# A change to a kernel

A Trainium2 kernel in Tile. Each change is traced through the code before it is run; then its result is given, and at the end why.

## The inputs

From the reference program:

~~~python
kernel_name = 'mk_gnn_resnorm_d1_gnn_r8_2c994b'
~~~

The reference program's inputs, by name, type and shape:

~~~text
x: float32 [6250, 64]
src: int32 [206250]
dst: int32 [206250]
edge_attr_64: float32 [206250, 64]
L0_gnn_u: float32 [1, 16]
L0_gnn_W1a: float32 [128, 128]
L0_gnn_b1a: float32 [128]
L0_gnn_W1b: float32 [64, 128]
L0_gnn_b1b: float32 [64]
L0_gnn_W2a: float32 [128, 128]
L0_gnn_b2a: float32 [128]
L0_gnn_W2b: float32 [64, 128]
L0_gnn_b2b: float32 [64]
L0_gnn_Wr: float32 [64, 128]
L0_gnn_br: float32 [64]
~~~

## The kernel

This version passes the check below. Parts that the changes do not touch are left out, as marked.

~~~python
from contextlib import ExitStack
import concourse.bass as bass
import concourse.tile as tile
from concourse import mybir
from concourse._compat import with_exitstack
from concourse.masks import make_identity
F32 = mybir.dt.float32
BF16 = mybir.dt.bfloat16
I32 = mybir.dt.int32
U16 = mybir.dt.uint16
AF = mybir.ActivationFunctionType
ALU = mybir.AluOpType
PSUM = bass.MemoryType.PSUM
DRAM = bass.MemoryType.DRAM
P = 128
EPS = 1e-5
GRP = 52
SUB = 4
RUNS = 4
RED = 8
@with_exitstack
def general_path(
# ... lines 23 to 39 left out
):
    nc = tc.nc
    N, D = x.shape
    H = w1aT.shape[1]
    E = src.shape[0]
    NT = E // P
    NB = N // P + 1
    assert E % P == 0 and N % P != 0 and 2 * D == P and H == P
    NS = -(-(NT + NB) // (RUNS * RED)) * RUNS * RED
    RUN = NS // RUNS
    NPAD = NS - NT
    W = D + 2
    const = ctx.enter_context(tc.tile_pool(name="const", bufs=1))
    dram = ctx.enter_context(tc.tile_pool(name="dram", bufs=1, space=DRAM))
    rows = dram.tile([P * NS, W], F32, name="rows")
    sums = dram.tile([P * NS, D + 1], F32, name="sums")
    by_edge = ctx.enter_context(ExitStack())
    ep = by_edge.enter_context(tc.tile_pool(name="edge", bufs=1))
    src_i = ep.tile([P, NT], I32, name="src_i")
    nc.sync.dma_start(src_i, src.rearrange("(p t) -> p t", p=P))
    dst_i = ep.tile([P, NT], I32, name="dst_i")
    nc.scalar.dma_start(dst_i, dst.rearrange("(p t) -> p t", p=P))
    ident = const.tile([P, P], F32, name="ident")
    make_identity(nc, ident)
    iota_i = const.tile([P, P], I32, name="iota_i")
    nc.gpsimd.iota(iota_i, pattern=[[1, P]], base=0, channel_multiplier=0)
    iota = const.tile([P, P], F32, name="iota")
    nc.vector.tensor_copy(iota, iota_i)
    diff_i = const.tile([P, P], I32, name="diff_i")
    nc.gpsimd.iota(diff_i, pattern=[[1, P]], base=0, channel_multiplier=-1)
    before = const.tile([P, P], F32, name="before")
    nc.vector.tensor_scalar(before, diff_i, 0.0, None, op0=ALU.is_gt)
    ones = const.tile([P, P], F32, name="ones")
    nc.vector.memset(ones, 1.0)
    part_i = const.tile([P, 1], I32, name="part_i")
    nc.gpsimd.iota(part_i, pattern=[[0, 1]], base=0, channel_multiplier=NS)
    q = ep.tile([P, NPAD], F32, name="q")
    nc.gpsimd.iota(q, pattern=[[P, NPAD]], base=0, channel_multiplier=1, allow_small_or_imprecise_dtypes=True)
    t_f = ep.tile([P, NS], F32, name="t_f")
    nc.gpsimd.iota(t_f, pattern=[[1, NS]], base=0, channel_multiplier=0, allow_small_or_imprecise_dtypes=True)
    padrow = const.tile([P, W], F32, name="padrow")
    nc.vector.memset(padrow, 0.0)
    nc.vector.memset(padrow[:, D + 1 : D + 2], -1.0)
    eps = const.tile([P, 1], F32, name="eps")
    nc.vector.memset(eps, EPS)
    def load(ap, name):
        t = const.tile(list(ap.shape), F32, name=name)
        nc.scalar.dma_start(t, ap)
        return t
    def column(ap, name):
        t = const.tile([ap.shape[0], 1], F32, name=name)
        nc.scalar.dma_start(t, ap.rearrange("(p o) -> p o", o=1))
        return t
    def row(ap, name):
        t = const.tile([P, ap.shape[0]], F32, name=name)
        nc.scalar.dma_start(t, bass.AP(tensor=ap.tensor, offset=ap.offset, ap=[[0, P], [1, ap.shape[0]]]))
        return t
# ... lines 97 to 102 left out
    ahead = 2
    assert NT % GRP == 0 and GRP % SUB == 0
    mp = by_edge.enter_context(tc.tile_pool(name="msg", bufs=ahead + 1))
    edge_v = edge.rearrange("(p t) f -> p t f", p=P)
    msgs = {}
    def loads(g):
        msg = mp.tile([P, GRP, 2 * D], F32, name="msg")
        msgs[g] = msg
        nc.sync.dma_start(msg[:, :, D:], edge_v[:, g * GRP : (g + 1) * GRP, :])
        for k in range(GRP):
            t = g * GRP + k
            nc.gpsimd.indirect_dma_start(
                out=msg[:, k, :D],
                out_offset=None,
                in_=x,
                in_offset=bass.IndirectOffsetOnAxis(ap=dst_i[:, t : t + 1], axis=0),
            )
    for g in range(min(ahead, ngrp)):
        loads(g)
    hi = ep.tile([P, NT], BF16, name="hi")
    aux = ep.tile([P, NT, 2], F32, name="aux")
    rowidx = ep.tile([P, NT], I32, name="rowidx")
    padidx = ep.tile([P, NPAD], I32, name="padidx")
    keep = const.tile([P, NS], F32, name="keep")
    lastidx = const.tile([P, NB], I32, name="lastidx")
    cross = const.tile([P, RUNS - 1, NB], F32, name="cross")
    running = [const.tile([P, NB], F32, name=f"running{i}") for i in range(2)]
    def to_rows(idx, slot_i, n, pool):
        a = pool.tile([P, n], I32, name="slot_lo")
        nc.vector.tensor_scalar(a, slot_i, P - 1, None, op0=ALU.bitwise_and)
        b = pool.tile([P, n], I32, name="slot_hi")
        nc.vector.tensor_scalar(b, slot_i, 7, None, op0=ALU.arith_shift_right)
        nc.vector.scalar_tensor_tensor(idx, a, float(NS), b, op0=ALU.mult, op1=ALU.add)
    with tc.tile_pool(name="sort", bufs=1) as sp, tc.tile_pool(name="sort_ps", bufs=1, space=PSUM) as spp:
        tmp_i = sp.tile([P, NT], I32, name="tmp_i")
        nc.vector.tensor_scalar(tmp_i, src_i, 7, None, op0=ALU.arith_shift_right)
        nc.vector.tensor_copy(hi, tmp_i)
        lo_i = sp.tile([P, NT], I32, name="lo_i")
# ... lines 141 to 143 left out
        cnt = sp.tile([P, NB], F32, name="cnt")
        mask0 = sp.tile([P, NT], BF16, name="mask0")
# ... lines 146 to 149 left out
        ps = spp.tile([P, 2, NB], F32, name="cnt_ps")
        nc.tensor.matmul(ps[:, 0, :], before, cnt, start=True, stop=True)
        nc.tensor.matmul(ps[:, 1, :], ones, cnt, start=True, stop=True)
        total = sp.tile([P, NB], F32, name="total")
        nc.vector.tensor_copy(total, ps[:, 1, :])
        tiles_i = sp.tile([P, NB], I32, name="tiles_i")
        nc.vector.tensor_scalar(tiles_i, total, 1.0, float(P - 1), op0=ALU.max, op1=ALU.add)
        tiles_s = sp.tile([P, NB], I32, name="tiles_s")
        nc.vector.tensor_scalar(tiles_s, tiles_i, 7, None, op0=ALU.arith_shift_right)
        tiles = sp.tile([P, NB], F32, name="tiles")
        nc.vector.tensor_copy(tiles, tiles_s)
        ends = sp.tile([P, NB], F32, name="ends")
        nc.vector.tensor_tensor_scan(ends, ones[:, :NB], tiles, 0.0, op0=ALU.mult, op1=ALU.add)
        starts = sp.tile([P, NB], F32, name="starts")
# ... lines 164 to 166 left out
        last = sp.tile([P, NB], F32, name="last")
        nc.vector.tensor_scalar(last, ends, -1.0, None, op0=ALU.add)
        part_f = sp.tile([P, 1], F32, name="part_f")
        nc.vector.tensor_copy(part_f, part_i)
        nc.vector.tensor_scalar(lastidx, last, part_f, None, op0=ALU.add)
        pads = sp.tile([P, NB], F32, name="pads")
        nc.vector.scalar_tensor_tensor(pads, tiles, float(P), total, op0=ALU.mult, op1=ALU.subtract)
        padend = sp.tile([P, NB], F32, name="padend")
        nc.vector.tensor_tensor_scan(padend, ones[:, :NB], pads, 0.0, op0=ALU.mult, op1=ALU.add)
        padstart = sp.tile([P, NB], F32, name="padstart")
        nc.vector.tensor_sub(padstart, padend, pads)
        pslot = sp.tile([P, NPAD], F32, name="pslot")
        nc.vector.tensor_copy(pslot, q)
        pedge = sp.tile([P, NPAD], F32, name="pedge")
# ... lines 181 to 185 left out
        pslot_i = sp.tile([P, NPAD], I32, name="pslot_i")
# ... lines 187 to 200 left out
    CH = min(8, ngrp)
    with (
        tc.tile_pool(name="slot", bufs=2) as slp,
        tc.tile_pool(name="slot1", bufs=1) as slp1,
        tc.tile_pool(name="orow", bufs=2) as op,
        tc.tile_pool(name="ew", bufs=3) as ew,
        tc.tile_pool(name="eps", bufs=2, space=PSUM) as eps_p,
    ):
        one16 = slp1.tile([P, CH * GRP], U16, name="one16")
        nc.vector.memset(one16, 1)
        state = {"i": 0}
        def slots(c0, c1):
            n = c1 - c0
            was, now = running[state["i"]], running[1 - state["i"]]
            state["i"] = 1 - state["i"]
            slot = slp1.tile([P, n], F32, name="slot", padded_shape=[P, CH * GRP])
            for b in range(NB):
                mask = slp.tile([P, n], U16, name="mask", padded_shape=[P, CH * GRP])
                nc.vector.tensor_scalar(mask, hi[:, c0:c1], float(b), None, op0=ALU.is_equal)
                scan = slp.tile([P, n], F32, name="scan", padded_shape=[P, CH * GRP])
                nc.vector.tensor_tensor_scan(
                    scan, one16[:, :n], mask, was[:, b : b + 1], op0=ALU.mult, op1=ALU.add
                )
                if b == 0:
                    nc.vector.tensor_copy(slot, scan)
                else:
                    nc.vector.copy_predicated(slot, mask, scan)
                if c1 < NT:
                    nc.scalar.copy(now[:, b : b + 1], scan[:, n - 1 : n])
            slot_i = slp1.tile([P, n], I32, name="slot_i", padded_shape=[P, CH * GRP])
            nc.vector.tensor_copy(slot_i, slot)
            to_rows(rowidx[:, c0:c1], slot_i, n, slp1)
        def scatter(idx, data):
            s = nc.gpsimd.indirect_dma_start(
                out=rows,
                out_offset=bass.IndirectOffsetOnAxis(ap=idx, axis=0),
                in_=data,
                in_offset=None,
            )
            tc.declare_no_dep(s.ins, group="slots", reason="each slot is written once")
            tc.add_to_no_dep_group("slots", s.ins)
        def edges(g):
            msg = msgs.pop(g)
            orow = op.tile([P, GRP, W], F32, name="orow")
            nc.scalar.copy(orow[:, :, D:], aux[:, g * GRP : (g + 1) * GRP, :])
            for k0 in range(0, GRP, SUB):
                tr = eps_p.tile([P, SUB * P], F32, name="tr")
                for j in range(SUB):
                    nc.tensor.transpose(tr[:, j * P : (j + 1) * P], msg[:, k0 + j, :], ident)
                mT = ew.tile([P, SUB * P], F32, name="mT")
                nc.vector.tensor_copy(mT, tr)
                p1 = eps_p.tile([P, SUB * P], F32, name="p1")
                nc.tensor.matmul(p1, w1a_t, mT, start=True, stop=True)
                h1 = ew.tile([P, SUB * P], F32, name="h1")
                nc.scalar.activation(h1, p1, AF.Relu, bias=b1a_t)
                p2 = eps_p.tile([P, SUB, D], F32, name="p2")
# ... lines 257 to 281 left out
    NF = N // P
    REM = N - NF * P
    np_ = ctx.enter_context(tc.tile_pool(name="node", bufs=1))
    zin = np_.tile([P, NB, 2 * D], F32, name="zin")
# ... lines 286 to 288 left out
    agg = np_.tile([P, NB, D + 1], F32, name="agg")
    ends_at = np_.tile([P, RUNS, D + 1], F32, name="ends_at")
    rows_v = rows.rearrange("(p r t) f -> p r t f", p=P, r=RUNS)
    sums_v = sums.rearrange("(p r t) f -> p r t f", p=P, r=RUNS)
    with (
        tc.tile_pool(name="rd", bufs=3) as rp,
        tc.tile_pool(name="rd_ps", bufs=6, space=PSUM) as rpp,
    ):
        was = None
        for t0 in range(0, RUN, RED):
            rt = rp.tile([P, RUNS, RED, W], F32, name="rt")
            nc.sync.dma_start(rt, rows_v[:, :, t0 : t0 + RED, :])
            oh = rp.tile([P, RUNS, RED, P], F32, name="oh")
# ... lines 302 to 307 left out
            acc = rp.tile([P, RUNS, RED, D + 1], F32, name="acc")
            for j in range(RED):
                ps = rpp.tile([P, RUNS, D + 1], F32, name="sum_ps")
# ... lines 311 to 324 left out
    with (
        tc.tile_pool(name="node1", bufs=1) as n1,
        tc.tile_pool(name="nw", bufs=3) as nw,
        tc.tile_pool(name="nw_ps", bufs=2, space=PSUM) as nps,
    ):
# ... lines 330 to 336 left out
        for r in range(RUNS - 1):
            part = n1.tile([P, NB, D + 1], F32, name="part")
# ... lines 339 to 345 left out
        xb = n1.tile([P, NB, D], F32, name="xb")
        nc.vector.tensor_add(xb, zin[:, :, :D], br_t[:, None, :].to_broadcast([P, NB, D]))
        rc = n1.tile([P, NB], F32, name="rc")
        y = n1.tile([P, NB, D], F32, name="y")
        mv = n1.tile([P, NB, 2], F32, name="mv")
        for b0 in range(0, NB, SUB):
            n = min(SUB, NB - b0)
            bs = slice(b0, b0 + n)
            nc.vector.tensor_scalar(rc[:, bs], agg[:, bs, D], 1.0, None, op0=ALU.max)
            nc.vector.reciprocal(rc[:, bs], rc[:, bs])
            nc.vector.tensor_tensor(
                zin[:, bs, D:], agg[:, bs, :D], rc[:, bs, None].to_broadcast([P, n, D]), op=ALU.mult
            )
            tr = nps.tile([P, SUB * P], F32, name="ntr")
            for j in range(n):
                nc.tensor.transpose(tr[:, j * P : (j + 1) * P], zin[:, b0 + j, :], ident)
            zT = nw.tile([P, SUB * P], F32, name="zT")
            nc.vector.tensor_copy(zT[:, : n * P], tr[:, : n * P])
            p1 = nps.tile([P, SUB * P], F32, name="np1")
            nc.tensor.matmul(p1[:, : n * P], w2a_t, zT[:, : n * P], start=True, stop=True)
            z1 = nw.tile([P, SUB * P], F32, name="z1")
            nc.scalar.activation(z1[:, : n * P], p1[:, : n * P], AF.Relu, bias=b2a_t)
            p2 = nps.tile([D, SUB * P], F32, name="np2")
            nc.tensor.matmul(p2[:, : n * P], w2b_t, z1[:, : n * P], start=True, stop=True)
            z2 = nw.tile([D, SUB * P], F32, name="z2")
            nc.scalar.activation(z2[:, : n * P], p2[:, : n * P], AF.Identity, bias=b2b_t)
            p3 = nps.tile([P, SUB, D], F32, name="np3")
# ... lines 373 to 377 left out
            st = nw.tile([P, SUB, 6], F32, name="st")
# ... lines 379 to 381 left out
        rstd = n1.tile([P, NB], F32, name="rstd")
# ... lines 383 to 390 left out
NG = 13
WIN = 64
STEP = 77
EPOCHS = (82, 17, 14, 7, 4)
HEAD = 325
FULL = (4, 8, 12, 16, 18)
BIG = 2.0**20
LATE = 4
BUFS = 3
RD = 6
SUMS, TILES = 3, 14
SEG = 25
PRE = 6
ROWS, EDGES, READS = 6, 4, 9
SPREAD = 4.8
EARLY = 14
CLEAR = 4
FAR = -1000.0
def order_of(ngr):
    return [i * STEP % ngr for i in range(ngr)]
# ... lines 411 to 433 left out
):
    nc = tc.nc
    D, N = xT.shape
    H = w1aT.shape[1]
    NT = srcT.shape[1]
    E = NT * P
    NB = N // P + 1
    NGR = NT // NG
    REM = N - (NB - 1) * P
    NE = len(EPOCHS)
    W = H + 2
    BLK = NG
    HALF = -(-NB // 2)
    T = BLK + 1
    order = order_of(NGR)
    assert NT % NG == 0 and NGR == sum(EPOCHS) and HEAD % BLK == 0 and sorted(order) == list(range(NGR))
    class Epoch:
        pass
    class Step:
        def __init__(self, epoch, at, lo, hi):
            self.epoch, self.at, self.lo, self.hi = epoch, at, lo, hi
    def by_bin(of_bin, of_rest):
        return [of_bin] * (NB - 1) + [of_rest]
    def edges_of(b, n):
        nodes = min(N, (b + 1) * P) - b * P
        mean = n * BLK * P * nodes * (1 / N - 1 / E)
        return nodes, mean, SPREAD * mean**0.5
    def low_of(b, n):
        _, mean, dev = edges_of(b, n)
        return max(0, int(mean - dev)) // P
    epochs, at_blk = [], 0
    for e, n in enumerate(EPOCHS):
        ep_ = Epoch()
        ep_.first, ep_.end = at_blk, at_blk + n
        at_blk += n
        taken = order[ep_.first : ep_.end]
        def top_of(b):
            nodes, mean, dev = edges_of(b, n)
            own = [
                min((g + 1) * N / NGR, b * P + nodes) - max(g * N / NGR, b * P)
                for g in taken
            ]
            own = sum(v for v in own if v > 0)
            rest = E % N if b == NB - 1 and NGR - 1 in taken else 0
            return -(-int(mean + own + rest + dev + 2 * SPREAD) // P)
        ep_.cap = by_bin(max(top_of(b) for b in range(NB - 1)), top_of(NB - 1))
        ep_.low = by_bin(low_of(0, n), low_of(NB - 1, n))
        ep_.steps, lo = [], by_bin(0, 0)
# ... lines 482 to 490 left out
    PADT = max(c - l for ep_ in epochs[:BUFS] for c, l in zip(ep_.cap, ep_.low))
    STRIDE = max(epochs[0].cap) * P
    for e, ep_ in enumerate(epochs[BUFS:]):
        assert all(a >= b for a, b in zip(epochs[e % BUFS].cap, ep_.cap))
    const = ctx.enter_context(tc.tile_pool(name="fconst", bufs=1))
    dram = ctx.enter_context(tc.tile_pool(name="fdram", bufs=1, space=DRAM))
    buffers = [dram.tile([NB * STRIDE, W], F32, name=f"rows{i}") for i in range(BUFS)]
    for e, ep_ in enumerate(epochs):
        ep_.rows = buffers[e % BUFS]
    relt = dram.tile([NGR, NG * P], BF16, name="relt")
    ytab = dram.tile([NB * P, H], F32, name="ytab")
    by_edge = ctx.enter_context(ExitStack())
    ep = by_edge.enter_context(tc.tile_pool(name="fedge", bufs=1))
    base_i = const.tile([1, NGR], I32, name="base_i")
    nc.sync.dma_start(base_i, first.rearrange("(o g) -> o g", o=1))
    at_i = const.tile([NGR, 1], I32, name="at_i")
    nc.sync.dma_start(at_i, first.rearrange("(g o) -> g o", o=1))
    rt_all = ep.tile([P, READS, RD * W], F32, name="rt")
    rts = [rt_all[:, i, :].rearrange("p (t f) -> p t f", f=W) for i in range(READS)]
    def lent(i, n):
        return rt_all.rearrange("p i f -> p (i f)")[:, i : i + n]
    src_i = lent(0, NT).bitcast(I32)
    nc.sync.dma_start(src_i[:, :HEAD], srcT[:, :HEAD])
    def load(ap, name):
        t = const.tile(list(ap.shape), F32, name=name)
        nc.sync.dma_start(t, ap)
        return t
    def column(ap, name):
        t = const.tile([ap.shape[0], 1], F32, name=name)
        nc.sync.dma_start(t, ap.rearrange("(p o) -> p o", o=1))
        return t
    w1x_t = const.tile([D + 1, H], F32, name="w1x_t")
    nc.scalar.dma_start(w1x_t[:D, :], w1aT[:D])
    nc.scalar.dma_start(w1x_t[D:, :], b1a.rearrange("(o p) -> o p", o=1))
    zT = const.tile([P, NB * P], F32, name="zT")
# ... lines 526 to 528 left out
    MV = 4
    mv = [const.tile([P, H], F32, name=f"mv{i}") for i in range(MV)]
# ... lines 531 to 534 left out
    iota_i = const.tile([P, P], I32, name="iota_i")
    nc.gpsimd.iota(iota_i, pattern=[[1, P]], base=0, channel_multiplier=0)
    diff_i = const.tile([P, P], I32, name="diff_i")
    nc.gpsimd.iota(diff_i, pattern=[[1, P]], base=0, channel_multiplier=-1)
    eye_b = const.tile([P, P], F32, name="eye_b")
    nc.vector.tensor_scalar(eye_b, diff_i, 0.0, BIG, op0=ALU.is_equal, op1=ALU.mult)
    ones = const.tile([P, P], F32, name="ones")
    nc.vector.memset(ones, 1.0)
    part_i = const.tile([P, 1], I32, name="part_i")
    nc.gpsimd.iota(part_i, pattern=[[0, 1]], base=0, channel_multiplier=1)
    part_f = const.tile([P, 1], F32, name="part_f")
    nc.vector.tensor_copy(part_f, part_i)
    for e, ep_ in enumerate(epochs):
        ep_.tot = const.tile([P, 2 * HALF], F32, name=f"tot{e}")
    win_i = const.tile([1, NGR], I32, name="win_i")
    nc.vector.tensor_scalar(win_i, base_i, float(N - WIN), None, op0=ALU.min)
    at_f = const.tile([NGR, 1], F32, name="at_f")
    nc.vector.tensor_scalar(at_f, at_i, float(N - WIN), None, op0=ALU.min)
    hi = ep.tile([P, NT], BF16, name="hi")
    lo = ep.tile([P, NT], BF16, name="lo")
    rowidx = ep.tile([P, NT], I32, name="rowidx")
    def bins(c0, c1):
        tmp_i = lent(NT, NT)[:, c0:c1].bitcast(I32)
        nc.vector.tensor_scalar(tmp_i, src_i[:, c0:c1], 7, None, op0=ALU.arith_shift_right)
        nc.vector.tensor_copy(hi[:, c0:c1], tmp_i)
        nc.vector.tensor_scalar(tmp_i, src_i[:, c0:c1], P - 1, None, op0=ALU.bitwise_and)
        nc.scalar.copy(lo[:, c0:c1], tmp_i)
    bins(0, HEAD)
    ident = const.tile([P, P], F32, name="ident")
    make_identity(nc, ident)
    padrow = const.tile([P, PADT * W], F32, name="padrow")
    nc.gpsimd.memset(padrow, 0.0)
    eps = const.tile([P, 1], F32, name="eps")
    nc.gpsimd.memset(eps, EPS)
    part = const.tile([P, NB, H + 1], F32, name="part")
    with (
        tc.tile_pool(name="orow", bufs=1) as op,
        tc.tile_pool(name="oh", bufs=2) as ohp,
        tc.tile_pool(name="node", bufs=4) as nodep,
        tc.tile_pool(name="cps", bufs=1, space=PSUM) as cpp,
        tc.tile_pool(name="slotp", bufs=1, space=PSUM) as slpp,
        tc.tile_pool(name="sps", bufs=2, space=PSUM) as spp,
        tc.tile_pool(name="hps", bufs=3, space=PSUM) as hp,
    ):
        by_slot = ctx.enter_context(ExitStack())
        rp = by_slot.enter_context(tc.tile_pool(name="rhs", bufs=1))
        slp = by_slot.enter_context(tc.tile_pool(name="slot", bufs=2))
        slp1 = by_slot.enter_context(tc.tile_pool(name="slot1", bufs=1))
        orows = [op.tile([P, BLK, W], F32, name=f"orow{i}") for i in range(ROWS)]
        for r in orows:
            nc.gpsimd.memset(r[:, :, H], 1.0)
        rhss = [rp.tile([P, NG * P], F32, name=f"rhs{i}") for i in range(EDGES)]
        def edges(g):
            nc.sync.dma_start(rhss[g % EDGES][:D, :], edgeT[:, g * NG * P : (g + 1) * NG * P])
        dst_i = lent(2 * NT, NG * P)[:NGR].bitcast(I32)
        nc.sync.dma_start(dst_i, dst.rearrange("(g e) -> g e", e=NG * P))
        edges(0)
        edges(1)
        rel = lent(2 * NT + NG * P, NG * P // 2)[:NGR].bitcast(BF16)
        nc.vector.tensor_scalar(rel, dst_i, at_f, None, op0=ALU.subtract)
        nc.sync.dma_start(relt, rel)
        out_of = const.tile([P, 2], F32, name="out_of")
        nc.vector.memset(out_of, 0.0)
        yv = ytab.rearrange("(b p) h -> p b h", p=P)
        for b0 in range(0, NB, SUB):
            n = min(SUB, NB - b0)
            ps = hp.tile([P, SUB, H], F32, name="h_ps")
            for j in range(n):
# ... lines 603 to 609 left out
        steady = cpp.tile([P, 512], F32, name="ramp")
        ramp = steady[:, :P]
        nc.vector.tensor_copy(ramp, iota_i)
        in_win = steady[:, P : P + 1]
        nc.vector.tensor_scalar(in_win, part_f, float(-D), None, op0=ALU.add)
        words = steady[:, P + 2 : P + 2 + HALF * T]
        nc.vector.memset(words, 1.0 + 0x3F80 * 2.0**-23)
        nc.vector.memset(words.rearrange("p (b t) -> p b t", t=T // 2)[:, :, 0], 1.0)
        on = words.bitcast(BF16)
        one_w = const.tile([P, P], BF16, name="one_w")
        nc.vector.memset(one_w, 1.0)
        before_w = const.tile([P, P], BF16, name="before_w")
        nc.vector.scalar_tensor_tensor(
            before_w, diff_i, 0.0, eye_b, op0=ALU.is_gt, op1=ALU.add
        )
        state = {"rt": 0, "bad": 3}
        none_b = const.tile([P, 2 * HALF], BF16, name="none_b")
        nc.vector.memset(none_b, 0.0)
        NBAD = 5 + 5 * NE + 2 * len(FULL)
        bad = const.tile([P, NBAD], F32, name="bad")
        nc.vector.memset(bad, 0.0)
        early = const.tile([P, 2 * HALF], F32, name="early")
        places = {}
        def place(lo, hi_):
            if (lo, hi_) not in places:
                places[lo, hi_] = const.tile([P, hi_ - lo], F32, name=f"place{lo}_{hi_}")
                for t0, n in tiles_of(lo, hi_):
                    at = slp.tile([P, 1], F32, name="at")
                    nc.vector.tensor_scalar(at, part_f, float(n), float(t0 * P), op0=ALU.mult, op1=ALU.add)
                    nc.vector.tensor_scalar(
                        places[lo, hi_][:, t0 - lo : t0 - lo + n], ramp[:, :n], at, None, op0=ALU.add
                    )
            return places[lo, hi_]
        def unused(ep_):
            st = ep_.steps[-1]
            for i, (b0, b1) in enumerate(((0, NB - 1), (NB - 1, NB))):
                n, c = b1 - b0, st.hi[b0] - st.lo[b0]
                m = const.tile([P, n * c], BF16, name=f"unused{epochs.index(ep_)}_{i}")
                nc.vector.tensor_tensor(
                    m.rearrange("p (b t) -> p b t", t=c),
                    place(st.lo[b0], st.hi[b0])[:, None, :].to_broadcast([P, n, c]),
                    ep_.tot[:, b0:b1, None].to_broadcast([P, n, c]),
                    op=ALU.is_ge,
                )
                ep_.unused = getattr(ep_, "unused", ()) + (m,)
        def wrong(tot, tiles, sign, pool):
            for b0, b1 in ((0, NB - 1), (NB - 1, NB)):
                if tiles[b0] > 0:
                    over = pool.tile([P, NB], F32, name="over")
                    nc.vector.tensor_scalar(
                        over[:, b0:b1], tot[:, b0:b1], float(tiles[b0] * P), None, op0=sign, op1=ALU.add,
                        accum_out=bad[:, state["bad"] :][:, :1],
                    )
                    state["bad"] += 1
        def tiles_of(lo, hi_):
            t0 = lo
            while t0 < hi_:
                n = -(-(hi_ - t0) // -(-(hi_ - t0) // RD))
                yield t0, n
                t0 += n
        def bins_of(k):
            ep_ = epoch_of[k]
            c0 = k * BLK
            oh = slp.tile([P, 2 * HALF * T], BF16, name="bins")
            had = slp.tile([P, 2 * HALF * T], BF16, name="had")
            by_bin = oh.rearrange("p (b t) -> p b t", t=T)
            was = none_b if k == ep_.first else state["had"][:, :, BLK]
            nc.vector.tensor_tensor(by_bin[:, :, 0], was, on.rearrange("p (b t) -> p b t", t=T)[:, :, 1], op=ALU.mult)
            nc.vector.tensor_tensor(
                by_bin[:, :, 1:],
                ramp[:, : 2 * HALF, None].to_broadcast([P, 2 * HALF, BLK]),
                hi[:, None, c0 : c0 + BLK].to_broadcast([P, 2 * HALF, BLK]),
                op=ALU.is_equal,
            )
            nc.vector.tensor_tensor_scan(had, on, oh, 0.0, op0=ALU.mult, op1=ALU.add)
            oh, had = (v.rearrange("p (b t) -> p b t", t=T) for v in (oh, had))
            state["had"] = had
            return oh, had
        def counts_of(oh, had):
            ps = slpp.tile([P, 2, 512], F32, name="cnt_ps")
            for i in range(2):
                v = ps[:, i, : HALF * T].rearrange("p (b t) -> p b t", t=T)
                b = slice(i * HALF, (i + 1) * HALF)
                nc.tensor.matmul(v, one_w, had[:, b, :], start=True, stop=False)
                nc.tensor.matmul(v[:, :, :BLK], before_w, oh[:, b, 1:], start=False, stop=True)
            return ps
        def slots(k, ps):
            ep_ = epoch_of[k]
            c0 = k * BLK
            at = (k - ep_.first) % SEG * BLK
            if at == 0:
                m = min(ep_.end - k, SEG) * BLK
                state["bin"] = slp1.tile([P, SEG * BLK], F32, name="bin_at")[:, :m]
                nc.vector.tensor_scalar(
                    state["bin"], hi[:, c0 : c0 + m], float(STRIDE), -BIG, op0=ALU.mult, op1=ALU.add
                )
            v = ps[:, :, : HALF * T].rearrange("p i (b t) -> p i b t", t=T)
            row = slp.tile([P, T], F32, name="row")
            nc.vector.tensor_reduce(row, v.rearrange("p i b t -> p t i b"), axis=mybir.AxisListType.XY, op=ALU.max)
            def by_now(t):
                nc.vector.tensor_copy(t.rearrange("p (i b) -> p i b", i=2), v[:, :, :, BLK])
            s = nc.vector.scalar_tensor_tensor(
                rowidx[:, c0 : c0 + BLK], row[:, :BLK], BIG + STRIDE - 1,
                state["bin"][:, at : at + BLK], op0=ALU.min, op1=ALU.add,
            )
            state["slots"] = s.ins
            if k + 1 == EARLY:
                by_now(early)
                wrong(early, epochs[0].low, ALU.is_gt, slp)
            for st in ep_.steps[:-1]:
                if k + 1 == st.at:
                    full = slp1.tile([P, 2 * HALF], F32, name="full")
                    by_now(full)
                    wrong(full, st.hi, ALU.is_lt, slp)
            if k + 1 == ep_.end:
                by_now(ep_.tot)
                unused(ep_)
                if (ep_.end - ep_.first) * BLK > 255:
                    most = slp.tile([P, 2 * HALF], F32, name="most")
                    nc.vector.tensor_scalar(
                        most, state["had"][:, :, BLK], 255.5, None, op0=ALU.is_gt, op1=ALU.add,
                        accum_out=bad[:, state["bad"] :][:, :1],
                    )
                    state["bad"] += 1
        def group(g):
            rhs = rhss[g % EDGES]
            if g > 1:
                edges(g)
            half = NG * P // 2
            rel = rhs[D:, :].bitcast(BF16).rearrange("p (h e) -> p h e", h=2)[:, :, half:]
            s = nc.sync.dma_start(
                rel, relt[g : g + 1, :].rearrange("o (h e) -> o h e", h=2).to_broadcast([WIN, 2, half])
            )
            with tc.issue_after(s.ins):
                w = nc.sync.value_load(win_i[0:1, g : g + 1], min_val=0, max_val=N - WIN)
            m = mv[g % MV]
            nc.sync.dma_start(m[D:, :], ytab[bass.ds(w, WIN), :])
            return rhs, rel, m
        def columns(g):
            rhs, rel, _ = made[g]
            nc.vector.tensor_tensor(
                rhs[D:, :].rearrange("p (h e) -> p h e", h=2), rel,
                in_win[D:, :, None].to_broadcast([WIN, 2, NG * P // 2]), op=ALU.is_equal,
            )
        made = {}
        def hidden(k, parts):
            orow = orows[k % ROWS]
            rhs, _, m = made[k]
            for k0, n in parts:
                ps = hp.tile([P, SUB, H], F32, name="h_ps")
                for j in range(n):
                    c = k0 + j
                    nc.tensor.matmul(ps[:, j, :], rhs[:, c * P : (c + 1) * P], m, start=True, stop=True)
                nc.scalar.activation(orow[:, k0 : k0 + n, :H], ps[:, :n, :], AF.Relu)
        def scatter(ep_, k):
            e, orow = epochs.index(ep_), orows[k % ROWS]
            for j in range(BLK):
                t = k * BLK + j
                s = nc.gpsimd.indirect_dma_start(
                    out=ep_.rows,
                    out_offset=bass.IndirectOffsetOnAxis(ap=rowidx[:, t : t + 1], axis=0),
                    in_=orow[:, j, :],
                    in_offset=None,
                )
                tc.declare_no_dep(s.ins, group=f"slots{e}", reason="each slot is written once")
                tc.add_to_no_dep_group(f"slots{e}", s.ins)
                tc.add_to_no_dep_group(f"block{k}", s.ins)
                scattered[t] = s.ins.name
                for i, st in enumerate(ep_.steps[:-1]):
                    if st.at <= k:
                        tc.declare_no_dep(s.ins, group=f"reads{i}", reason="later edges have later slots")
                if k < EARLY:
                    tc.declare_no_dep(s.ins, group="cleared", reason="no edge has these slots yet")
                if k == EARLY and j == 0:
                    for c in cleared:
                        tc.add_manual_dep(
                            s.ins, c.name,
                            mybir.DependencyInfo(mybir.DependencyClass.Sync, mybir.DependencyReason.DATA),
                            reason="edges may have these slots",
                        )
        cleared, scattered = [], {}
        def clear(e, i):
            ep_ = epochs[e]
            v = ep_.rows.rearrange("(b s) f -> b s f", b=NB)
            step = (NB - 1) // CLEAR
            parts = [(i * step, (i + 1) * step)] + [(NB - 1, NB)] * (i == CLEAR - 1)
            for b0, b1 in parts:
                c, l = ep_.cap[b0], ep_.low[b0]
                if c == l:
                    continue
                s = nc.scalar.dma_start(
                    v[b0:b1, l * P : c * P, :].rearrange("b (p r) f -> p b (r f)", p=P),
                    padrow[:, None, : (c - l) * W].to_broadcast([P, b1 - b0, (c - l) * W]),
                )
                if e == 0:
                    tc.declare_no_dep(s.ins, group="slots0", reason="no edge has these slots yet")
                    tc.add_to_no_dep_group("cleared", s.ins)
                    cleared.append(s.ins)
        def read(k, st, b0, nb, t0, n):
# ... lines 809 to 818 left out
            for t in range((st.at - 1) * BLK, st.at * BLK):
                tc.add_manual_dep(
# ... lines 821 to 825 left out
        def nodes_of(st, reads):
            ep_ = st.epoch
            res, at_tile = ohp.tile([P, TILES, P], F32, name="oh"), 0
            for b0, nb, t0, n, rt in reads:
                node = rt[:, :, H + 1]
                if st is ep_.steps[-1] and t0 + n > ep_.low[b0]:
                    rest = int(b0 == NB - 1)
                    at = (0 if rest else b0 * (st.hi[b0] - st.lo[b0])) + t0 - st.lo[b0]
                    node = nodep.tile([P, RD], F32, name="node")[:, : nb * n]
# ... lines 835 to 844 left out
            return res
        def summed(st, reads, oh, of_bin, done):
            last, at_tile = st is steps[-1], 0
            for b0, nb, t0, n, rt in reads:
# ... lines 849 to 860 left out
        def reads_of(st):
            res, b = [], 0
            while b < NB:
                lo, hi_ = st.lo[b], st.hi[b]
                nb, c = 1, hi_ - lo
                while b + nb < NB and (st.lo[b + nb], st.hi[b + nb]) == (lo, hi_) and (nb + 1) * c <= RD:
                    nb += 1
                res += [(b, nb, t0, n) for t0, n in tiles_of(lo, hi_)]
                b += nb
            return res
        def groups_of(st):
            res, bins_, tiles = [], 0, 0
            for b, nb, t0, n in reads_of(st):
                c = nb * (st.hi[b] - st.lo[b])
                if t0 == st.lo[b]:
                    if not res or bins_ + nb > SUMS or tiles + c > TILES:
                        res.append([])
                        bins_, tiles = 0, 0
                    bins_, tiles = bins_ + nb, tiles + c
                res[-1].append((b, nb, t0, n))
            return res
        class Sums:
            def __init__(self, k, st, reads):
                self.st, self.reads = st, [(*r, read(k, st, *r)) for r in reads]
                self.b0 = reads[0][0]
                self.nb = reads[-1][0] + reads[-1][1] - self.b0
        issued, marked, totals = [], [], []
        def mark():
            if issued:
                g = issued.pop(0)
                g.oh = nodes_of(g.st, g.reads)
                marked.append(g)
        def collect(n):
            while len(totals) > n:
                g = totals.pop(0)
                to = part[:, g.b0 : g.b0 + g.nb, :]
                if g.st is steps[0]:
                    nc.scalar.copy(to, g.ps[:, : g.nb, :])
                else:
                    nc.vector.tensor_add(to, to, g.ps[:, : g.nb, :])
        def sum_next():
            if not marked:
                mark()
            g = marked.pop(0)
            g.ps = spp.tile([P, SUMS, H + 1], F32, name="sum_ps")
            summed(g.st, g.reads, g.oh, lambda b: g.ps[:, b - g.b0, :], lambda b: None)
            totals.append(g)
            mark()
            collect(1)
        epoch_of = [ep_ for ep_ in epochs for _ in range(ep_.end - ep_.first)]
        groups_at = [[] for _ in range(NGR + LATE)]
        for st, after in zip(steps, steps[1:]):
            grs = groups_of(st)
# ... lines 914 to 916 left out
        to_issue = []
        def issue(k):
            while to_issue and sum(len(g.reads) for g in issued + marked) + len(to_issue[0][1]) <= READS:
                issued.append(Sums(k, *to_issue.pop(0)))
        clears = {2 + 2 * i: (0, i) for i in range(CLEAR)}
        for e in range(1, BUFS):
            clears.update({8 * e + 2 + 2 * i: (e, i) for i in range(CLEAR)})
        assert max(clears) < EPOCHS[0] and 2 * CLEAR < EARLY
        nq = zT
        xr = const.tile([P, NB, D], F32, name="xr")
        def nodes_ahead(b0):
            n = min(SUB, NB - b0)
            cols = slice(b0 * P, (b0 + n) * P)
            qp = hp.tile([P, SUB * P], F32, name="h_ps")
            nc.tensor.matmul(qp[:, : n * P], w2x_t, zT[: D + 1, cols], start=True, stop=True)
            xp = hp.tile([P, 2, SUB, D], F32, name="h_ps")
# ... lines 933 to 949 left out
        for g in range(3):
            made[g] = group(g)
        slots(0, counts_of(*bins_of(0)))
        columns(0)
        columns(1)
        for k, ep_ in enumerate(epoch_of):
            if k + 1 < NGR:
                ahead = bins_of(k + 1)
            if k + 3 < NGR:
                made[k + 3] = group(k + 3)
            due = len(issued) + len(marked) + len(to_issue)
            to_issue += groups_at[k]
            nc.scalar.copy(orows[k % ROWS][:, :, H + 1], lo[:, k * BLK : (k + 1) * BLK])
            hidden(k, ((0, 4), (4, 3), (7, 3)))
            if k == 0:
                bins(HEAD, NT)
                for i, o in enumerate((ALU.min, ALU.max)):
                    nc.vector.tensor_reduce(out_of[:NGR, i : i + 1], rel, axis=mybir.AxisListType.X, op=o)
            if k == 1:
                wn1b, wn2b = load(w1b, "wn1b"), load(w2b, "wn2b")
                b1b_c, b2b_c = column(b1b, "b1b_c"), column(b2b, "b2b_c")
                w2x_t = const.tile([D + 1, H], F32, name="w2x_t")
# ... lines 972 to 975 left out
                wrx_t = const.tile([D + 1, D], F32, name="wrx_t")
                nc.sync.dma_start(wrx_t[:D, :], wrT[D:])
                nc.sync.dma_start(wrx_t[D:, :], br.rearrange("(o p) -> o p", o=1))
            if k == 4:
                wps = slpp.tile([P, P], F32, name="cnt_ps")
                nc.tensor.matmul(wps, wn1b, w2m_t, start=True, stop=True)
                wam_t = const.tile([P, P], F32, name="wam_t")
                nc.vector.tensor_copy(wam_t, wps)
                wps = slpp.tile([P, D], F32, name="cnt_ps")
                nc.tensor.matmul(wps, wn2b, wrz_t, start=True, stop=True)
                wzz_t = const.tile([P, D], F32, name="wzz_t")
                nc.vector.tensor_copy(wzz_t, wps)
                nwzz_t = const.tile([P, D], F32, name="nwzz_t")
                nc.vector.tensor_scalar(nwzz_t, wps, -1.0, None, op0=ALU.mult)
                wps = slpp.tile([P, H + D], F32, name="cnt_ps")
                nc.tensor.matmul(wps[D : D + 1, :H], b1b_c, w2m_t, start=True, stop=True)
                nc.tensor.matmul(wps[D : D + 1, H:], b2b_c, wrz_t, start=True, stop=True)
                nc.vector.tensor_add(w2x_t[D:, :], w2x_t[D:, :], wps[D : D + 1, :H])
                nc.vector.tensor_add(wrx_t[D:, :], wrx_t[D:, :], wps[D : D + 1, H:])
                nc.vector.tensor_add(wrx_t[:D, :], wrx_t[:D, :], ident[:D, :D])
            if 0 <= k - PRE < -(-NB // SUB):
                nodes_ahead((k - PRE) * SUB)
            if k in clears:
                clear(*clears[k])
            issue(k)
            if k + 1 < NGR:
                ahead = counts_of(*ahead)
            if due > 0:
                sum_next()
                issue(k)
            hidden(k, ((10, 3),))
            made.pop(k)
            scatter(ep_, k)
            if k + 1 < NGR:
                slots(k + 1, ahead)
            for _ in range(due - 1):
                sum_next()
                issue(k)
            if due == 0:
                collect(0)
            if k + 2 < NGR:
                columns(k + 2)
        for k in range(NGR, NGR + LATE):
            to_issue += groups_at[k]
            issue(k)
            while issued or marked:
                sum_next()
                issue(k)
        collect(0)
        in_order.close()
        last = steps[-1]
        NF = N // P
        cnt_all = const.tile([P, NB], F32, name="cnt_all")
        by_slot.close()
        with tc.tile_pool(name="nw", bufs=2) as nw:
            pending = []
            def finish(b, ps):
                if not pending:
                    pending.append((b, nw.tile([P, SUB, H], F32, name="agg"), hp.tile([P, SUB * P], F32, name="h_ps")))
# ... lines 1035 to 1037 left out
                rc = nw.tile([P, 1], F32, name="rc")
                nc.vector.tensor_scalar(rc, ps[:, H:], 1.0, None, op0=ALU.max)
                nc.vector.reciprocal(rc, rc)
                nc.scalar.activation(agg[:, j, :], ps[:, :H], AF.Copy, scale=rc)
# ... lines 1042 to 1045 left out
            def nodes(b0, n, tr):
                cols = slice(b0 * P, (b0 + n) * P)
                aT = nw.tile([P, SUB * P], F32, name="aT")
                nc.scalar.copy(aT[:, : n * P], tr[:, : n * P])
                p1 = hp.tile([P, SUB * P], F32, name="h_ps")
                nc.tensor.matmul(p1[:, : n * P], wam_t, aT[:, : n * P], start=True, stop=True)
                nc.vector.tensor_max(nq[:, cols], nq[:, cols], p1[:, : n * P])
                p3 = hp.tile([P, SUB, D], F32, name="h_ps")
# ... lines 1054 to 1057 left out
                y = nw.tile([P, SUB, D], F32, name="y")
                nc.vector.tensor_add(y[:, :n, :], p3[:, :n, :], xr[:, b0 : b0 + n, :])
                st = nw.tile([P, SUB, 6], F32, name="st")
                mvr = nw.tile([P, SUB, 2], F32, name="mvr")
# ... lines 1062 to 1064 left out
                rstd = nw.tile([P, SUB], F32, name="rstd")
                nc.scalar.activation(rstd[:, :n], mvr[:, :n, 1], AF.Sqrt, bias=eps)
                nc.vector.reciprocal(rstd[:, :n], rstd[:, :n])
                off = nw.tile([P, SUB], F32, name="off")
# ... lines 1069 to 1071 left out
                for j in range(n):
                    nc.scalar.activation(
                        y[:, j, :], y[:, j, :], AF.Identity, bias=off[:, j : j + 1], scale=rstd[:, j : j + 1]
                    )
                full = min(n, NF - b0)
                if full > 0:
                    nc.scalar.dma_start(
# ... lines 1079 to 1082 left out
            def sum_last():
                reads = [pipe.pop(0)]
                oh, sums = nodes_of(last, reads), {}
                def of_bin(b):
                    if b not in sums:
                        sums[b] = spp.tile([P, SUMS, H + 1], F32, name="sum_ps")[:, 0, :]
                    return sums[b]
                summed(last, reads, oh, of_bin, lambda b: finish(b, sums[b]))
# ... lines 1091 to 1102 left out
            past = nw.tile([P, 1], F32, name="past")
            nc.vector.tensor_scalar(past, part_f, float(REM), None, op0=ALU.is_ge)
            nc.vector.tensor_add(cnt_all[:, NB - 1 :], cnt_all[:, NB - 1 :], past)
            none = nw.tile([P, NB], F32, name="none")
# ... lines 1107 to 1110 left out
            bad_ps = slpp.tile([P, NBAD], F32, name="cnt_ps")
            nc.tensor.matmul(bad_ps, ones, bad, start=True, stop=True)
            sum_bad = nw.tile([P, 1], F32, name="sum_bad")
# ... lines 1114 to 1116 left out
_WEIGHTS = ["W1a", "b1a", "W1b", "b1b", "W2a", "b2a", "W2b", "b2b", "Wr", "br"]
def kernel(**inputs):
# ... lines 1119 to 1127 left out
    of = (np.asarray(order_of(src.size // (P * NG)))[:, None] * (P * NG) + np.arange(P * NG)).reshape(-1)
# ... lines 1129 to 1146 left out
    ap = {
        k: nc.dram_tensor(k, a.shape, mybir.dt.from_np(a.dtype), kind="ExternalInput").ap()
# ... lines 1149 to 1151 left out
    out = nc.dram_tensor("out_dram", x.shape, F32, kind="ExternalOutput").ap()
    weights = [ap[k] for k in _WEIGHTS]
    with tile.TileContext(nc) as tc:
        with tc.tile_pool(name="flag", bufs=1) as fp:
            flag = fp.tile([P, 1], I32, name="flag")
# ... lines 1157 to 1164 left out
~~~

## The check

Each version is built for the chip and then run in the instruction-level simulator with its race detector on. The run must end, and the outputs must be finite and agree with the reference within bounds. A version can fail by a data race, a semaphore race, a deadlock, NaN or inf, wrong values, a read of memory that it has not written, or a refusal by the build. The simulator fills memory that was never written with NaN and refuses most reads of bytes that still belong to an earlier tile. Tile gives a tile its slot at its first write; tiles of one tag take their slots in the order in which the code first writes them, while other ready work may be reordered; a deadlock over slots is found when the kernel is built.

## Change 1, to the kernel above

~~~diff
--- before.py
+++ after.py
@@ -401,7 +401,7 @@
 SUMS, TILES = 3, 14
 SEG = 25
 PRE = 6
-ROWS, EDGES, READS = 6, 4, 9
+ROWS, EDGES, READS = 5, 4, 9
 SPREAD = 4.8
 EARLY = 14
 CLEAR = 4
@@ -569,7 +569,7 @@
     part = const.tile([P, NB, H + 1], F32, name="part")
     with (
         tc.tile_pool(name="orow", bufs=1) as op,
-        tc.tile_pool(name="oh", bufs=2) as ohp,
+        tc.tile_pool(name="oh", bufs=3) as ohp,
         tc.tile_pool(name="node", bufs=4) as nodep,
         tc.tile_pool(name="cps", bufs=1, space=PSUM) as cpp,
         tc.tile_pool(name="slotp", bufs=1, space=PSUM) as slpp,
@@ -667,6 +667,7 @@
                 n = -(-(hi_ - t0) // -(-(hi_ - t0) // RD))
                 yield t0, n
                 t0 += n
+        hads = {}
         def bins_of(k):
             ep_ = epoch_of[k]
             c0 = k * BLK
@@ -683,7 +684,7 @@
             )
             nc.vector.tensor_tensor_scan(had, on, oh, 0.0, op0=ALU.mult, op1=ALU.add)
             oh, had = (v.rearrange("p (b t) -> p b t", t=T) for v in (oh, had))
-            state["had"] = had
+            state["had"] = hads[k] = had
             return oh, had
         def counts_of(oh, had):
             ps = slpp.tile([P, 2, 512], F32, name="cnt_ps")
@@ -727,7 +728,7 @@
                 if (ep_.end - ep_.first) * BLK > 255:
                     most = slp.tile([P, 2 * HALF], F32, name="most")
                     nc.vector.tensor_scalar(
-                        most, state["had"][:, :, BLK], 255.5, None, op0=ALU.is_gt, op1=ALU.add,
+                        most, hads[k][:, :, BLK], 255.5, None, op0=ALU.is_gt, op1=ALU.add,
                         accum_out=bad[:, state["bad"] :][:, :1],
                     )
                     state["bad"] += 1
@@ -952,15 +953,19 @@
         slots(0, counts_of(*bins_of(0)))
         columns(0)
         columns(1)
+        ahead = bins_of(1)
         for k, ep_ in enumerate(epoch_of):
-            if k + 1 < NGR:
-                ahead = bins_of(k + 1)
             if k + 3 < NGR:
                 made[k + 3] = group(k + 3)
             due = len(issued) + len(marked) + len(to_issue)
             to_issue += groups_at[k]
             nc.scalar.copy(orows[k % ROWS][:, :, H + 1], lo[:, k * BLK : (k + 1) * BLK])
+            if k + 1 < NGR:
+                counts = counts_of(*ahead)
             hidden(k, ((0, 4), (4, 3), (7, 3)))
+            if k + 2 < NGR:
+                columns(k + 2)
+                ahead = bins_of(k + 2)
             if k == 0:
                 bins(HEAD, NT)
                 for i, o in enumerate((ALU.min, ALU.max)):
@@ -998,23 +1003,18 @@
             if k in clears:
                 clear(*clears[k])
             issue(k)
-            if k + 1 < NGR:
-                ahead = counts_of(*ahead)
-            if due > 0:
-                sum_next()
-                issue(k)
-            hidden(k, ((10, 3),))
-            made.pop(k)
-            scatter(ep_, k)
-            if k + 1 < NGR:
-                slots(k + 1, ahead)
-            for _ in range(due - 1):
-                sum_next()
-                issue(k)
+            for i in range(max(due, 1)):
+                if due > 0:
+                    sum_next()
+                    issue(k)
+                if i == 0 and k + 1 < NGR:
+                    slots(k + 1, counts)
+                if i == min(1, max(due, 1) - 1):
+                    hidden(k, ((10, 3),))
+                    made.pop(k)
+                    scatter(ep_, k)
             if due == 0:
                 collect(0)
-            if k + 2 < NGR:
-                columns(k + 2)
         for k in range(NGR, NGR + LATE):
             to_issue += groups_at[k]
             issue(k)
~~~

### Trace

1. The hunks in order.
 - `ROWS` 6 → 5: one fewer `orow` tile, index `k % 5`.
 - `ohp` bufs 2 → 3: tag `oh`, `[P, 14, 128]` F32.
 - `hads = {}`, with `state["had"] = hads[k] = had`: views of tag `had` in `slp` (bufs 2).
 - `most` reads `hads[k]`.
 - `ahead = bins_of(1)` before the loop, then `bins_of(k + 2)` and `columns(k + 2)` after the first `hidden`.
 - `counts = counts_of(*ahead)` moves to before the first `hidden`: tag `cnt_ps` in `slpp`, bufs 1, two PSUM banks.
 - The tail becomes a loop over `max(due, 1)` holding `sum_next`, `slots(k + 1, counts)`, `hidden(k, ((10, 3),))` and `scatter`.

2. Space. An `orow` is 13 × 130 × 4 = 6760 bytes per partition, now freed. An `oh` is 14 × 128 × 4 = 7168 bytes, added. Net growth is 408 bytes before padding, and PSUM pools do not change. No full total can be formed, and the growth is small.

3. `orows[k % 5]`. Block 5 writes the tile that block 0's scatters read. The scatters' no-dep groups are "slots", "reads" and "cleared", all reasoned about `ep_.rows`, and the source `orow` is a tracked tile. Does a group also hide the read of `orow`? The same declarations cover reuse at distance 6, and distance 5 changes only when the wait bites. `block{k}` is consumed in the left-out part of `read`; whether `ROWS` appears there cannot be told. No fault shown.

4. The `had` chain. Before the loop: `bins_of(0)` (slot 0), then `bins_of(1)` (slot 1), which reads `state["had"]` of 0. Iteration 0: `counts_of` reads `oh`/`had` of 1, then `bins_of(2)` takes slot 0, whose last reader was `bins_of(1)`. `slots(1)` follows and may read `hads[1]`, still in slot 1. Middle trip k = 80: `bins_of(82)` has `k == ep_.first`, so it starts from `none_b`; `slots(81)` then reads `hads[81]` for `most`, in slot 1, while 82 is in slot 0. Using `state["had"]` there would now have read block 82, which is why the name changed. Last trip: k = 122 builds counts of 123 from `bins_of(123)`, made at k = 121; k = 123 builds nothing. Closed by bufs 2 and the `hads[k]` key.

5. `hi` coverage. `bins_of(2)` at k = 0 is issued before `bins(HEAD, NT)` and reads columns 26..38, below 325. The first beyond 325 is block 25, built at k = 23. `slots(0)` reads 0..324, and `slots(25)` comes at k = 24. All are written first.

6. `columns(k + 2)`. At k = 0 it needs `made[2]`, from `for g in range(3)`; at k = 1 it needs `made[3]`, put there at k = 0. It writes `rhss[(k + 2) % 4]`, which `hidden(k + 2)` reads two trips later, while the remaining `hidden(k, ((10, 3),))` reads `rhss[k % 4]`: different tiles. `group(k + 3)` takes the third. Nothing overlaps.

7. The new tail. With due 0 or 1 the loop runs once: optional sum, slots, hidden, scatter. With due = 3: i = 0 sums and runs slots, i = 1 sums then hides and scatters, i = 2 sums. `due` sums and one scatter in each case. `scatter(k)` reads `rowidx` of block k, written by `slots(k)` in trip k - 1. A second `issue(k)` now precedes `scatter(k)`; the printed `issue(k)` ahead of the tail already preceded it, and groups are admitted by `groups_at[k]`. A third `oh` covers the order of marks. `ep_.tot` and `unused` are written earlier than before, ahead of last-step reads.

8. `cnt_ps` in the ordinary trip. `counts_of` of k + 1 first writes the only slot at the head of trip k. Its previous owner, block k, was last read by `slots(k)` in trip k - 1. The new owner is read by `slots(k + 1, counts)` in the tail of trip k. Does anything between head and tail ask for this tag? The printed body at `k == 4` does.

9. Trip 4 by hand. `counts = counts_of(*ahead)` writes counts of block 5 into the single slot. Later in the same trip: `wps = slpp.tile([P, P], F32, name="cnt_ps")` and `nc.tensor.matmul(wps, wn1b, w2m_t, ...)`. That matmul is the first write of a new tile of the tag, so it needs the counts released. The release needs every accessor of the counts, including the `tensor_reduce` of `slots(5, counts)`, which the code writes only in the tail. Between them stand `nc.vector.tensor_copy(wam_t, wps)` on the same Vector queue and two more `wps` tiles. Before the change `counts_of(5)` came after all three, so the slot was free.

10. Could the scheduler lift `slots(5)` over the `wps` work? `slots(5)` reads counts, `hi` and `state["bin"]`, and takes `row`; none depends on `wps`. Free reordering would therefore resolve the wait. However, the main loop ends with `in_order.close()`, so some context named `in_order` covers work before that point; its opening is left out. If it keeps issue in code order, as its name says, the matmul waits on a Vector read that stands behind `tensor_copy(wam_t, wps)`, which waits on that matmul. The Trainium skill's PSUM page says Vector queues are strict FIFO, so once issued in code order the read cannot pass the copy. That is a cycle over a slot.

11. `EARLY` and clears. `slots(14)`, `k + 1 == EARLY` for block 13 and the manual dependencies at block 14 use their own block index, unaffected by the moves. The `bad` columns are still taken in block order.

12. Weighing. Data placement, `had` lifetimes, row indices and the new tail hold up. The one structural fault is at k = 4: two live tiles of tag `cnt_ps` with one buffer, the older one's last reader written after the newer one's first write. Only a reordering across that block would save it, and `in_order` points against one. The likely outcome is a slot deadlock found at the build, before any simulated value; a pass remains possible if Vector work may be lifted.

Verdict before the run: it deadlocks (chance of passing: 24 in 100).

### Result

The version deadlocked.

~~~text
DeadlockException: Deadlock detected!
Tile cnt_ps_749 (needed by I-750, InstMatmult from kernel.py::986) is waiting for a slot of tag 'cnt_ps' (without tag= or offset=, a tile's tag is its name) of pool 'slotp' (bufs=1); all of that tag's slots are held by cnt_ps_722.
If the tiles on a line above must be live at the same time, raise bufs= for their tag or give some of them another tag.
  line 1154, in kernel: with tile.TileContext(nc) as tc:
~~~

## Trying a fix

Steps 9 and 10 found it: `cnt_ps_749`, needed by matmul I-750, is the first `wps` at `k == 4`; `cnt_ps_722` is block 5's counts, holding the `bufs=1` slot until `slots(5, counts)`. All three `wps` tiles need another tag; `h_ps` already rotates three one-bank slots.

~~~diff
--- before.py
+++ after.py
@@ -983,9 +983,9 @@
                 nc.sync.dma_start(wrx_t[D:, :], br.rearrange("(o p) -> o p", o=1))
             if k == 4:
-                wps = slpp.tile([P, P], F32, name="cnt_ps")
+                wps = hp.tile([P, P], F32, name="h_ps")
                 nc.tensor.matmul(wps, wn1b, w2m_t, start=True, stop=True)
                 wam_t = const.tile([P, P], F32, name="wam_t")
                 nc.vector.tensor_copy(wam_t, wps)
-                wps = slpp.tile([P, D], F32, name="cnt_ps")
+                wps = hp.tile([P, D], F32, name="h_ps")
                 nc.tensor.matmul(wps, wn2b, wrz_t, start=True, stop=True)
                 wzz_t = const.tile([P, D], F32, name="wzz_t")
@@ -993,5 +993,5 @@
                 nwzz_t = const.tile([P, D], F32, name="nwzz_t")
                 nc.vector.tensor_scalar(nwzz_t, wps, -1.0, None, op0=ALU.mult)
-                wps = slpp.tile([P, H + D], F32, name="cnt_ps")
+                wps = hp.tile([P, H + D], F32, name="h_ps")
                 nc.tensor.matmul(wps[D : D + 1, :H], b1b_c, w2m_t, start=True, stop=True)
                 nc.tensor.matmul(wps[D : D + 1, H:], b2b_c, wrz_t, start=True, stop=True)
~~~

No `wps` now waits for the counts. Each `h_ps` owner is read by code written before its slot is needed again. The widest `wps` takes 192 × 4 = 768 bytes of a 2048-byte bank, so PSUM stays at 1 + 2 + 2 + 3 = 8 banks. The final `bad_ps` follows the last counts. The main risk is a hidden second fault: the 408 extra SBUF bytes, or the left-out read dependencies. Chance of passing: 77 in 100.

The patched version passed the check.

The run confirms that trip 4 builds and that the 408 extra SBUF bytes and the moved tail pass the check; the patched version was not run on a chip. The patch cures the fault for the check and keeps every line of the change. Its cost is that the three `wps` tiles share the `h_ps` slots with `hidden`. "All three `wps` tiles need another tag" is too strong: writing the counts after that block in trip 4 is another place to mend.

## Why change 1 failed

The rule is one slot per buffer of a tag, held until the owner's accessors are done; it comes from the message and the code. Before the change, `ahead = counts_of(*ahead)` stood after the `k == 4` block, so all three `wps` tiles were read and released before the counts took the slot.

On a chip. The build stops while the instructions are being ordered, so no program exists and nothing reaches a chip.

The trace in hindsight. The forecast was right, and step 9 decided it. Step 7 is loose where it says "A second `issue(k)` now precedes `scatter(k)`": the old code already ran one `issue(k)` ahead of the tail and, when `due > 0`, another after `sum_next()`. What is new, and only with `due` of 2 or more, is a second `sum_next()` with its `issue(k)` before `scatter`. Step 10 is wrong in one detail that changes nothing: `slots(5)` does not read `hi`, because that read is under `if at == 0:` and `at` is 65 for block 5. Step 10 guessed at `in_order`, whose opening is left out; the result settles that the reader was not lifted over the `wps` work. Step 3 left the use of `block{k}` open, and the patched version passes with that code unchanged.

To carry over. When a tile's first write is moved earlier past other code while its last reader stays behind, check every tile of the same tag and pool first written in between against `bufs`, including one-off setup under an `if` that borrows the tag.
